# A change to a kernel

A Trainium2 kernel in raw Bass. Each change is traced through the code before it is run; then its result is given, and at the end why.

## The inputs

The reference program's inputs, by name, type and shape:

~~~text
x: float32 [50000, 64]
src: int32 [25000]
dst: int32 [25000]
edge_attr_64: float32 [25000, 64]
edge_type_4: int32 [25000]
L0_gnn_W_msg_w: float32 [64, 128]
L0_gnn_W_msg_b: float32 [64]
L0_gnn_W_apply_w: float32 [64, 128]
L0_gnn_W_apply_b: float32 [64]
L1_gnn_W: float32 [4, 64, 64]
L1_gnn_b: float32 [4, 64]
L1_gnn_w_ih: float32 [192, 64]
L1_gnn_w_hh: float32 [192, 64]
L1_gnn_b_ih: float32 [192]
L1_gnn_b_hh: float32 [192]
~~~

## The kernel

This version passes the check below. Parts that the changes do not touch are left out, as marked.

~~~python
import concourse.bass as bass
from concourse import mybir
from contextlib import ExitStack
F32 = mybir.dt.float32
I32 = mybir.dt.int32
BF16 = mybir.dt.bfloat16
U8 = mybir.dt.uint8
ALU = mybir.AluOpType
ACT = mybir.ActivationFunctionType
AX = mybir.AxisListType
P = 128
N = 50000
E = 25000
D = 64
NT = 4
STEPS = 5
EPS = 1e-5
ET = -(-E // P)
Q = 4
NQ = ET // Q
R = 7
NR = NQ // R
BT = N // P
NB = P * BT
TAIL = N - NB
G = 6
NG = BT // G
H = 2 * Q
HL = BT - H * (NQ - 1)
CH = 2 * R
X_RING = 5
ROWS = NB + P * ET
SKIP = 1000000
TAIL_P = E % P
def flat(ap):
    return ap.rearrange("p a b -> p (a b)")
def pipeline(eng, n, lags, back=2, tail=0):
    deep = max(lag for lag, _ in lags)
    for s in range(deep + back):
        for lag, body in lags:
            if s >= lag:
                body(s - lag)
    with eng.Fori(deep + back, n - tail) as s:
        for lag, body in lags:
            body(s - lag)
    for s in range(n - tail, n + deep):
        for lag, body in lags:
            if s - lag < n:
                body(s - lag)
class Steps:
    def __init__(self, sem, per):
        self.sem, self.per = sem, per
    def begin(self, eng, it):
        self.eng, self.it, self.done = eng, it, 0
    def mark(self, ins):
        self.done += 1
        assert self.done <= self.per
        ins.then_inc(self.sem, 1)
    def link(self, ins):
        self.mark(ins)
        self.eng.wait_ge(self.sem, self.per * self.it + self.done)
    def end(self):
        assert self.done == self.per, (self.done, self.per)
    def wait(self, eng, it, k=None):
        if isinstance(it, int) and it < 0:
            return
        eng.wait_ge(self.sem, self.per * it + (self.per if k is None else k))
def program(nc, x, edge_attr, dst_col, dst_next, dst_row, prev_last, src_col, slot_node, type_col,
            wm_t, bm, wa_t, ba, wl_t, bl, wih_t, whh_t, bih, bhh, out):
    ctx = ExitStack()
    with ctx:
        def sb(name, shape, dt=F32):
            return ctx.enter_context(nc.sbuf_tensor(name, shape, dt))
        def sem(name):
            return ctx.enter_context(nc.semaphore(name))
        node_row = nc.dram_tensor("node_row", [N, 1], I32, kind="Internal").ap()
        h0_tab = nc.dram_tensor("h0_tab", [N, D], F32, kind="Internal").ap()
        x1_tab = nc.dram_tensor("x1_tab", [ROWS, D], F32, kind="Internal").ap()
        state = [nc.dram_tensor(f"state{k}", [ROWS, D], F32, kind="Internal").ap() for k in range(STEPS)]
        def node_part(tab):
            return tab[0:NB, :].rearrange("(p t) d -> p (t d)", t=BT)
        def slot_part(tab):
            return tab[NB:ROWS, :].rearrange("(p t) d -> p (t d)", t=ET)
# ... lines 84 to 146 left out
        def carve(at, width):
            return shared[:, at * D:(at + width) * D]
        def tiles(ap, n):
            return ap.rearrange("p (n d) -> p n d", n=n)
# ... lines 151 to 157 left out
        ps = ctx.enter_context(nc.psum_tensor("ps", [P, 8, 512], F32))
# ... lines 159 to 201 left out
        def hold(eng):
            eng.sem_inc(s_held, 1)
        def gates_a():
            return ps[:, 4:6, :].rearrange("p a (t c) -> p (a t) c", c=4 * D)
        def gates_b():
            return ps[:, 6:8, :].rearrange("p a (t c) -> p (a t) c", c=4 * D)
# ... lines 208 to 210 left out
        def _(sp):
            def load(dst, src):
                consts.append(1)
                sp.dma_start(dst, src).then_inc(s_const, 16)
# ... lines 215 to 247 left out
            W = G * D
            x_v, h0_v = node_part(x), node_part(h0_tab)
            def b0_load(i):
                b0_vc.wait(sp, i - X_RING, 1)
                sp.dma_start(nring[:, bass.ds((i % X_RING) * W, W)], x_v[:, bass.ds(i * W, W)]).then_inc(b0_ld, 16)
            def b0_store_h0(i):
                b0_vb.wait(sp, i)
                sp.dma_start(h0_v[:, bass.ds(i * W, W)], flat(stage[:, :, :])).then_inc(b0_sth, 16)
            def b0_store_x1(i):
                b0_vc.wait(sp, i, 1)
                sp.dma_start(node_part(x1_tab)[:, bass.ds(i * W, W)], flat(x1b[:, :, :])).then_inc(b0_stx, 16)
            def b0_store_state(i):
                b0_vd.wait(sp, i)
                sp.dma_start(node_part(state[0])[:, bass.ds(i * W, W)], flat(hnew[:, 0:G, :])).then_inc(b0_sts, 16)
            def b0_arrived(s, n):
                if not isinstance(n, int) or n > 0:
                    sp.wait_ge(s, 16 * n)
                    hold(sp)
            pipeline(sp, NG, [(0, lambda i: b0_arrived(b0_ld, i)), (0, b0_load),
                              (2, lambda i: b0_arrived(b0_sth, i)), (2, b0_store_h0),
                              (4, lambda i: b0_arrived(b0_stx, i)), (4, b0_store_x1),
                              (5, lambda i: b0_arrived(b0_sts, i)), (5, b0_store_state)], back=7)
            C = CH * P
            def rows_in(r):
                if not isinstance(r, int) or r > 1:
                    sp.wait_ge(s_same, 2 * r - 2)
                sp.dma_start(drow[:, bass.ds((r % 2) * C, C)], dst_row[:, bass.ds(r * C, C)].to_broadcast([P, C])
                             ).then_inc(s_drow, 16)
                sp.wait_ge(s_drow, 16 * (r + 1))
                hold(sp)
# ... lines 278 to 281 left out
            V = Q * D
            def a0_load(i):
                b0_arrived(a0_ea, i)
                a0_he.wait(sp, i - 4)
                sp.dma_start(nring[:, bass.ds((i % 4) * V, V)], edge_attr[:, bass.ds(i * V, V)]).then_inc(a0_ea, 16)
            def a0_store_x1(i):
                a0_upd.wait(sp, i, 5)
                sp.dma_start(slot_part(x1_tab)[:, bass.ds(i * V, V)], flat(x1b[:, 0:Q, :])).then_inc(a0_stx, 16)
                sp.wait_ge(a0_stx, 16 * (i + 1))
                hold(sp)
            def a0_store(i):
                a0_vd.wait(sp, i)
                sp.dma_start(slot_part(state[0])[:, bass.ds(i * V, V)], h_slot[:, bass.ds(i * V, V)]).then_inc(a0_sts, 16)
                sp.wait_ge(a0_sts, 16 * (i + 1))
                hold(sp)
            sp.wait_ge(b0_sth, 16 * NG)
            b0_vd.wait(sp, NG - 1)
            pipeline(sp, NQ, [(0, a0_load), (4, a0_store_x1), (5, a0_store)], back=5)
            for k in range(STEPS):
                last = k == STEPS - 1
# ... lines 302 to 307 left out
                def cols(i):
                    w = (HL if isinstance(i, int) and i == NQ - 1 else H) * D
                    return bass.ds(i * H * D, w), w
# ... lines 311 to 323 left out
                def b_store(i):
                    it = i + k * NQ
                    if last:
                        sp.wait_ge(b_fin, i + 1)
                    else:
                        b_new.wait(sp, it)
                    c, w = cols(i)
                    sp.dma_start(dst_t[:, c], flat((fin if last else hnew)[:, :, :])[:, 0:w]).then_inc(b_st, 16)
                    sp.wait_ge(b_st, 16 * (it + 1))
                    hold(sp)
                def a_store(i):
                    it = i + k * NQ
                    a_new.wait(sp, it)
                    sp.dma_start(slot_part(state[k + 1])[:, bass.ds(i * V, V)],
                                 h_slot[:, bass.ds(i * V, V)]).then_inc(a_st, 16)
                    sp.wait_ge(a_st, 16 * (it + 1))
                    hold(sp)
                pipeline(sp, NQ, [(0, b_load), (2, b_store)] + ([] if last else [(4, a_store)]), back=6, tail=1)
            def f_load(i):
                if not isinstance(i, int):
                    sp.wait_ge(f_v, i - 3)
                sp.dma_start(nring[:, bass.ds((i % 4) * V, V)], slot_part(x1_tab)[:, bass.ds(i * V, V)]).then_inc(f_ld, 16)
                sp.wait_ge(f_ld, 16 * (i + 1))
                hold(sp)
# ... lines 348 to 354 left out
        def _(pool):
            setup = [0]
            def mark(ins):
                setup[0] += 1
                ins.then_inc(s_setup, 1)
                pool.wait_ge(s_setup, setup[0])
# ... lines 361 to 385 left out
            T = R * Q
            pool.wait_ge(s_prep, 9)
            pool.wait_ge(s_minit, 32)
            def step(ins):
                ins.then_inc(s_pool, 1)
# ... lines 391 to 419 left out
            def a0_quad_in(r, q):
                i = r * R + q
                for j in range(Q):
                    t = q * Q + j
                    pool.indirect_dma_start(out=xring[:, t * D:(t + 1) * D], out_offset=None, in_=x[:, :],
                                            in_offset=bass.IndirectOffsetOnAxis(ap=idx_st[:, 0, t:t + 1], axis=0)
                                            ).then_inc(a0_g[q], 16)
                    pool.indirect_dma_start(out=ring[:, t * D:(t + 1) * D], out_offset=None, in_=h0_tab[:, :],
                                            in_offset=bass.IndirectOffsetOnAxis(ap=idx_st[:, 1, t:t + 1], axis=0)
                                            ).then_inc(a0_g[q], 16)
            def forward(sems, q, r, per, quad_sem):
                pool.wait_ge(sems[q], per * (r + 1))
                pool.sem_inc(quad_sem, 1)
# ... lines 433 to 460 left out
                        it = r * R + q + k * NQ
                        a_stg.wait(pool, it - R)
                        hold(pool)
                        for j in range(Q):
                            t = q * Q + j
                            pool.indirect_dma_start(out=ring[:, t * D:(t + 1) * D], out_offset=None, in_=state[k][:, :],
                                                    in_offset=bass.IndirectOffsetOnAxis(ap=idx_st[:, 0, t:t + 1], axis=0)
                                                    ).then_inc(a_g[q], 16)
                        if q:
                            forward(a_g, q - 1, r + k * NR, 16 * Q, a_quad)
                    forward(a_g, R - 1, r + k * NR, 16 * Q, a_quad)
                a_round(0)
                with pool.Fori(1, NR) as r:
                    a_round(r)
                done += NR
            pool.wait_ge(b_st, 16 * NQ * STEPS)
            def f_round(r):
                step(pool.tensor_copy(idx_st[:, 0, :], own_idx[:, bass.ds(r * T, T)]))
                pool.wait_ge(s_pool, done + r + 1)
                for q in range(R):
                    pool.wait_ge(f_v, r * R + q + 1)
                    hold(pool)
                    for j in range(Q):
                        t = q * Q + j
                        pool.indirect_dma_start(out=out[:, :],
                                                out_offset=bass.IndirectOffsetOnAxis(ap=idx_st[:, 0, t:t + 1], axis=0),
                                                in_=ring[:, t * D:(t + 1) * D], in_offset=None,
                                                bounds_check=N - 1, oob_is_err=False).then_inc(f_sc[q], 16)
            f_round(0)
            with pool.Fori(1, NR) as r:
                for q in range(R):
                    pool.wait_ge(f_sc[q], 16 * Q * r)
                f_round(r)
            for q in range(R):
                pool.wait_ge(f_sc[q], 16 * Q * NR)
        @block.scalar
        def _(act):
            def copy(out_, in_):
                return nc.scalar.activation(out_, in_, ACT.Copy)
            def root(u, n, p=P):
                return nc.scalar.activation(ln_s[0:p, u, 3, 0:n], ln_s[0:p, u, 2, 0:n], ACT.Sqrt,
                                            bias=eps[0:p, :], scale=1.0 / D)
            act.wait_ge(s_setup, 24)
            act.wait_ge(s_prep, 5)
            root(0, 1, TAIL).then_inc(s_tailc, 1)
            def square(u, n):
                return nc.scalar.activation(ln_q[:, u, 0:n, :], ln_c[:, u, 0:n, :], ACT.Square)
            def one(steps, it, ins):
                steps.begin(act, it)
                steps.mark(ins())
                steps.end()
            def b0_root1(i):
                b0_vd.wait(act, i, 1)
                one(b0_rt1, i, lambda: root(1, G))
            def b0_root0(i):
                b0_vb.wait(act, i, 1)
                one(b0_rt0, i, lambda: root(0, G))
            def b0_copy(i):
                b0_tr.wait(act, i)
                b0_mm.wait(act, i - 1)
                b0_ev.begin(act, i)
                b0_ev.mark(copy(hT[0:D, 0:3 * P], ps[0:D, 0, 0:3 * P]))
                b0_ev.mark(copy(hT[0:D, 3 * P:6 * P], ps[0:D, 1, 0:3 * P]))
                b0_ev.end()
            def b0_square1(i):
                b0_vc.wait(act, i)
                b0_vd.wait(act, i - 1, 1)
                one(b0_sq1, i, lambda: square(1, G))
            def b0_square0(i):
                b0_va.wait(act, i)
                b0_vb.wait(act, i - 1, 1)
                one(b0_sq0, i, lambda: square(0, G))
            pipeline(act, NG, [(4, b0_root1), (1, b0_root0), (2, b0_copy), (3, b0_square1), (0, b0_square0)])
            b0_vd.wait(act, NG - 1)
            act.wait_ge(b0_stx, 16 * NG)
            V = Q * D
            def a0_he_in(i):
                a0_he.begin(act, i)
                act.wait_ge(a0_quad, i + 1)
                a0_p0.wait(act, i - 1)
                a0_he.mark(copy(he[:, :, 0:D], tiles(ring[:, bass.ds((i % R) * V, V)], Q)))
                act.wait_ge(a0_ea, 16 * (i + 1))
                a0_he.mark(copy(he[:, :, D:2 * D], tiles(nring[:, bass.ds((i % 4) * V, V)], Q)))
                a0_he.end()
            def a0_copy(i):
                a0_p0.wait(act, i)
                a0_p1.wait(act, i - 1)
                one(a0_ev, i, lambda: copy(heT, ps[:, 0, :]))
            def a0_hi(i):
                a0_msg.wait(act, i, 1)
                a0_p2.wait(act, i - 1, 1)
                a0_cut.begin(act, i)
                a0_cut.mark(copy(parts[:, 0, :, 0:D], m[:, :, :]))
            def a0_mid(i):
                a0_msg.wait(act, i, 2)
                a0_cut.mark(copy(parts[:, 1, :, 0:D], mres[:, :, :]))
                a0_cut.end()
            def a0_root0(i):
                a0_vb.wait(act, i, 1)
                one(a0_rt0, i, lambda: root(0, Q))
            def a0_copy_h(i):
                a0_p2.wait(act, i)
                a0_p3.wait(act, i - 1)
                one(a0_evh, i, lambda: copy(hT[0:D, 0:Q * P], ps[0:D, 1, :]))
            def a0_root1(i):
                a0_vd.wait(act, i, 1)
                one(a0_rt1, i, lambda: root(1, Q))
            def a0_square0(i):
                a0_va.wait(act, i)
                a0_vb.wait(act, i - 1, 1)
                one(a0_sq0, i, lambda: square(0, Q))
            def a0_square1(i):
                a0_upd.wait(act, i)
                a0_vd.wait(act, i - 1, 1)
                one(a0_sq1, i, lambda: square(1, Q))
            pipeline(act, NQ, [(4, a0_root1), (1, a0_root0), (1, a0_hi), (1, a0_mid), (2, a0_copy_h),
                               (0, a0_he_in), (3, a0_square1), (0, a0_copy), (0, a0_square0)])
            a0_vd.wait(act, NQ - 1)
            for k in range(STEPS):
                at = lambda i: i + k * NQ
                def stage_nodes(i):
                    act.wait_ge(b_ld, 16 * (at(i) + 1))
                    b_tr.wait(act, at(i) - 1)
                    one(b_stg, at(i), lambda: copy(flat(stage_b), nring[:, bass.ds((at(i) % 4) * H * D, H * D)]))
                def copy_nodes(u):
                    def body(i):
                        b_tr.wait(act, at(i), u + 1)
                        b_gate.wait(act, at(i) - 1, u + 1)
                        if u == 0:
                            b_ev.begin(act, at(i))
                        b_ev.mark(copy(hT_b[0:D, u * Q * P:(u + 1) * Q * P], ps[0:D, 0, :]))
                    return body
                def sigmoid_nodes(u):
                    def body(i):
                        b_gate.wait(act, at(i), u + 1)
                        if u == 0:
                            b_sig.begin(act, at(i))
                            b_new.wait(act, at(i) - 1)
                        b_sig.mark(nc.scalar.activation(rz_b[:, u * Q:(u + 1) * Q, :], gates_b()[:, :, 0:2 * D], ACT.Sigmoid))
                    return body
                def tanh_nodes(i):
                    b_pre.wait(act, at(i))
                    b_new.wait(act, at(i) - 1)
                    one(b_tanh, at(i), lambda: nc.scalar.activation(flat(cn_b), flat(pre_b), ACT.Tanh))
                def stage_src(i):
                    act.wait_ge(a_quad, at(i) + 1)
                    a_tr.wait(act, at(i) - 1)
                    one(a_stg, at(i), lambda: copy(flat(stage[:, 0:Q, :]), ring[:, bass.ds((i % R) * V, V)]))
                def copy_src(i):
                    a_tr.wait(act, at(i))
                    a_mm.wait(act, at(i) - 1)
                    one(a_ev, at(i), lambda: copy(hT[0:D, 0:Q * P], ps[0:D, 0, :]))
                def type0(i):
                    a_mm.wait(act, at(i))
                    a_res.wait(act, at(i) - 1)
                    one(a_m0, at(i), lambda: copy(m[:, :, :], psf[:, 512:1536].rearrange("p (a t d) -> p a t d", t=NT, d=D)[:, :, 0, :]))
                def hi(i):
                    a_msg.wait(act, at(i))
                    a_agg.wait(act, at(i) - 1)
                    a_cut.begin(act, at(i))
                    a_cut.mark(copy(parts[:, 0, :, 0:D], m[:, :, :]))
                def mid(i):
                    a_res.wait(act, at(i), 1)
                    a_cut.mark(copy(parts[:, 1, :, 0:D], mres[:, :, :]))
                    a_cut.end()
                def stage_slots(i):
                    a_trh.wait(act, at(i) - 1)
                    one(a_stgh, at(i), lambda: copy(flat(stage2[:, :, :]), h_slot[:, bass.ds(i * V, V)]))
                def copy_slots(i):
                    a_trh.wait(act, at(i))
                    a_gate.wait(act, at(i) - 1)
                    one(a_evh, at(i), lambda: copy(stack[D:2 * D, :], ps[0:D, 0, :]))
                def sigmoid_slots(i):
                    a_gate.wait(act, at(i))
                    a_new.wait(act, at(i) - 1)
                    one(a_sig, at(i), lambda: nc.scalar.activation(rz[:, :, :], gates_a()[:, :, 0:2 * D], ACT.Sigmoid))
                def tanh_slots(i):
                    a_pre.wait(act, at(i))
                    one(a_tanh, at(i), lambda: nc.scalar.activation(flat(cn[:, :, :]), flat(pre[:, :, :]), ACT.Tanh))
                pipeline(act, NQ, [(2, hi), (2, tanh_nodes), (2, mid), (2, stage_slots), (3, sigmoid_slots),
                                   (2, copy_slots), (3, tanh_slots), (0, stage_nodes), (1, sigmoid_nodes(0)),
                                   (0, copy_nodes(0)), (0, stage_src), (1, type0), (0, copy_src),
                                   (1, sigmoid_nodes(1)), (0, copy_nodes(1))])
        @block.vector
        def _(dve):
            count = [0]
            def link(ins):
                count[0] += 1
                ins.then_inc(s_prep, 1)
                dve.wait_ge(s_prep, count[0])
            def ln_head(st, u, src, n, p=P):
                wide = lambda a: a.rearrange("p (n o) -> p n o", o=1).to_broadcast([p, n, D])
                st(nc.vector.tensor_reduce(ln_s[0:p, u, 0, 0:n], src, axis=AX.X, op=ALU.add))
                st(nc.vector.tensor_scalar(ln_s[0:p, u, 1, 0:n], ln_s[0:p, u, 0, 0:n], -1.0 / D, None, ALU.mult))
                st(nc.vector.tensor_tensor(ln_c[0:p, u, 0:n, :], src, wide(ln_s[0:p, u, 1, 0:n]), ALU.add))
                st(nc.vector.tensor_tensor(ln_q[0:p, u, 0:n, :], ln_c[0:p, u, 0:n, :], ln_c[0:p, u, 0:n, :], ALU.mult))
            def ln_sum(u, n, p=P):
                return nc.vector.tensor_reduce(ln_s[0:p, u, 2, 0:n], ln_q[0:p, u, 0:n, :], axis=AX.X, op=ALU.add)
            def ln_inv(u, n, p=P):
                return nc.vector.reciprocal(ln_s[0:p, u, 4, 0:n], ln_s[0:p, u, 3, 0:n])
            def ln_out(u, dst, n, p=P):
                wide = ln_s[0:p, u, 4, 0:n].rearrange("p (n o) -> p n o", o=1).to_broadcast([p, n, D])
                return nc.vector.scalar_tensor_tensor(dst, ln_c[0:p, u, 0:n, :], 0.0, wide, ALU.max, ALU.mult)
            dve.wait_ge(s_tail, 16)
            ln_head(link, 0, x1b[0:TAIL, 0:1, :], 1, TAIL)
            link(ln_sum(0, 1, TAIL))
            dve.wait_ge(s_tailc, 1)
            link(ln_inv(0, 1, TAIL))
            link(ln_out(0, hnew[0:TAIL, 0:1, :], 1, TAIL))
            dve.wait_ge(s_const, 16 * len(consts))
            link(nc.vector.tensor_tensor(last_f[:, :], dst_i[:, :], dstn_i[:, :], ALU.is_equal))
            link(nc.vector.scalar_tensor_tensor(own_idx[:, :], last_f[:, :], float(SKIP), dst_i[:, :], ALU.mult, ALU.add))
            link(nc.vector.tensor_copy(dst_f[:, :], dst_i[:, :]))
            link(nc.vector.tensor_copy(prev_f[:, :], prev_i[:, :]))
            for t in range(3):
                link(nc.vector.tensor_scalar(tmask[:, t, :], type_i[:, :], float(t + 1), None, ALU.is_equal))
            dve.wait_ge(s_setup, 24)
            link(nc.vector.tensor_tensor(wh[D:D + 1, :], brow_i[D:D + 1, 0:3 * D], brow_h[D:D + 1, 0:3 * D], ALU.add))
            link(nc.vector.tensor_tensor(b3acc[:, 0, :], b3f[:, 0, :], b3f[:, 1, :], ALU.add))
            link(nc.vector.tensor_copy(b3part[:, 0, :], b3acc[:, 0, :]))
            link(nc.vector.tensor_tensor(b3acc[:, 1, :], b3acc[:, 0, :], b3part[:, 0, :], ALU.subtract))
            link(nc.vector.tensor_copy(b3part[:, 1, :], b3acc[:, 1, :]))
            link(nc.vector.tensor_tensor(b3acc[:, 0, :], b3acc[:, 1, :], b3part[:, 1, :], ALU.subtract))
            link(nc.vector.tensor_scalar(b3acc[:, 1, :], b3part[:, 0, :], ident[0:3, 0:1], None, ALU.mult))
            link(nc.vector.scalar_tensor_tensor(b3acc[:, 1, :], b3part[:, 1, :], ident[0:3, 1:2], b3acc[:, 1, :], ALU.mult, ALU.add))
            link(nc.vector.scalar_tensor_tensor(bias3[0:3, :], b3acc[:, 0, :], ident[0:3, 2:3], b3acc[:, 1, :], ALU.mult, ALU.add))
            dve.wait_ge(s_tail, 32)
            W = G * D
            def ln_centre(st, u, src, n):
                wide = ln_s[:, u, 1, 0:n].rearrange("p (n o) -> p n o", o=1).to_broadcast([P, n, D])
                st.link(nc.vector.tensor_reduce(ln_s[:, u, 0, 0:n], src, axis=AX.X, op=ALU.add))
                st.link(nc.vector.tensor_scalar(ln_s[:, u, 1, 0:n], ln_s[:, u, 0, 0:n], -1.0 / D, None, ALU.mult))
                st.mark(nc.vector.tensor_tensor(ln_c[:, u, 0:n, :], src, wide, ALU.add))
            def xs(i):
                return tiles(nring[:, bass.ds((i % X_RING) * W, W)], G)
            def stored(s, i):
                if not isinstance(i, int) or i > 0:
                    dve.wait_ge(s, 16 * i)
            def b0_sum1(i):
                b0_vd.begin(dve, i)
                b0_sq1.wait(dve, i)
                b0_vd.mark(ln_sum(1, G))
            def b0_sum0(i):
                b0_vb.begin(dve, i)
                b0_sq0.wait(dve, i)
                b0_vb.mark(ln_sum(0, G))
            def b0_x1(i):
                b0_vc.begin(dve, i)
                b0_mm.wait(dve, i)
                stored(b0_stx, i)
                b0_vc.link(nc.vector.scalar_tensor_tensor(x1b, tiles(ps[:, 2, 0:W], G), 0.0, xs(i), ALU.max, ALU.add))
            def b0_out1(i):
                b0_rt1.wait(dve, i)
                b0_vd.link(ln_inv(1, G))
                stored(b0_sts, i)
                b0_vd.mark(ln_out(1, hnew[:, 0:G, :], G))
                b0_vd.end()
            def b0_out0(i):
                b0_rt0.wait(dve, i)
                b0_vb.link(ln_inv(0, G))
                b0_tr.wait(dve, i - 1)
                stored(b0_sth, i)
                b0_vb.mark(ln_out(0, stage[:, :, :], G))
                b0_vb.end()
            def b0_centre1(i):
                b0_vd.wait(dve, i - 1)
                b0_sq1.wait(dve, i - 1)
                ln_centre(b0_vc, 1, x1b, G)
                b0_vc.end()
            def b0_centre0(i):
                b0_va.begin(dve, i)
                dve.wait_ge(b0_ld, 16 * (i + 1))
                b0_vb.wait(dve, i - 1)
                ln_centre(b0_va, 0, xs(i), G)
                b0_va.end()
            pipeline(dve, NG, [(4, b0_sum1), (1, b0_sum0), (3, b0_x1), (4, b0_out1), (1, b0_out0),
                               (3, b0_centre1), (0, b0_centre0)])
            with dve.Fori(0, ET // CH) as r:
                dve.wait_ge(s_drow, 16 * (r + 1))
                rows = drow[:, bass.ds((r % 2) * CH * P, CH * P)].rearrange("p (t e) -> p t e", e=P)
                def wide(v, p):
                    return v[:, bass.ds(r * CH, CH)].rearrange("p (t o) -> p t o", o=1).to_broadcast([p, CH, P])
                def tile_block(v):
                    return v[:, bass.ds(r * CH * P, CH * P)].rearrange("p (t e) -> p t e", e=P)
                nc.vector.tensor_tensor(tile_block(same), rows, wide(dst_f, P), ALU.is_equal).then_inc(s_same, 1)
                nc.vector.tensor_tensor(tile_block(cont), rows[0:D + 1], wide(prev_f, D + 1), ALU.is_equal).then_inc(s_same, 1)
            dve.wait_ge(s_same, 2 * ET // CH)
            V = Q * D
            dve.wait_ge(b0_stx, 16 * NG)
            dve.wait_ge(b0_sts, 16 * NG)
            link(nc.vector.memset(aggT, 0.0))
            link(nc.vector.memset(stack[:, :], 0.0))
            def xq(i):
                return tiles(xring[:, bass.ds((i % R) * V, V)], Q)
            def a0_sum1(i):
                a0_vd.begin(dve, i)
                a0_sq1.wait(dve, i)
                a0_vd.mark(ln_sum(1, Q))
            def a0_sum0(i):
                a0_vb.begin(dve, i)
                a0_sq0.wait(dve, i)
                a0_vb.mark(ln_sum(0, Q))
            def a0_m(i):
                a0_msg.begin(dve, i)
                a0_p1.wait(dve, i)
                a0_cut.wait(dve, i - 1)
                bias = bm_all[:, :].rearrange("p (o d) -> p o d", o=1).to_broadcast([P, Q, D])
                a0_msg.link(nc.vector.tensor_tensor(m[:, :, :], tiles(ps[:, 2, 0:V], Q), bias, ALU.add))
            def a0_out1(i):
                a0_rt1.wait(dve, i)
                a0_vd.link(ln_inv(1, Q))
                a0_vd.mark(ln_out(1, tiles(h_slot[:, bass.ds(i * V, V)], Q), Q))
                a0_vd.end()
            def a0_rest(i):
                a0_cut.wait(dve, i, 1)
                a0_msg.link(nc.vector.tensor_tensor(mres[:, :, :], m[:, :, :], parts[:, 0, :, 0:D], ALU.subtract))
            def a0_out0(i):
                a0_rt0.wait(dve, i)
                a0_vb.link(ln_inv(0, Q))
                a0_p2.wait(dve, i - 1)
                a0_vb.mark(ln_out(0, stage[:, 0:Q, :], Q))
                a0_vb.end()
            def a0_low(i):
                a0_cut.wait(dve, i, 2)
                a0_msg.mark(nc.vector.tensor_tensor(parts[:, 2, :, 0:D], mres[:, :, :], parts[:, 1, :, 0:D], ALU.subtract))
                a0_msg.end()
            def a0_update(i):
                a0_upd.begin(dve, i)
                a0_p3.wait(dve, i)
                agg = ps[:, 5, 0:Q * (D + 1)].rearrange("p (a b) -> p a b", b=D + 1)
                a0_upd.link(nc.vector.tensor_scalar(rdeg[:, 0, :], agg[:, :, D], 1.0, None, ALU.max))
                a0_upd.link(nc.vector.reciprocal(rdeg[:, 1, :], rdeg[:, 0, :]))
                wide = rdeg[:, 1, :].rearrange("p (n o) -> p n o", o=1).to_broadcast([P, Q, D])
                a0_upd.link(nc.vector.tensor_tensor(fin[:, 0:Q, :], agg[:, :, 0:D], wide, ALU.mult))
                a0_upd.link(nc.vector.tensor_tensor(fin[:, 0:Q, :], tiles(ps[:, 6, 0:V], Q), fin[:, 0:Q, :], ALU.add))
                stored(a0_stx, i)
                a0_upd.link(nc.vector.scalar_tensor_tensor(x1b[:, 0:Q, :], fin[:, 0:Q, :], 0.0, xq(i), ALU.max, ALU.add))
                a0_vd.wait(dve, i - 1)
                ln_centre(a0_upd, 1, x1b[:, 0:Q, :], Q)
                a0_upd.end()
            def a0_sums(i):
                a0_sum.begin(dve, i)
                a0_p2.wait(dve, i, 1)
                a0_p3.wait(dve, i - 1)
                for j in range(Q):
                    before = (j + Q - 1) % Q * P + P - 1
                    c = slice(j * P, (j + 1) * P)
                    a0_sum.link(nc.vector.scalar_tensor_tensor(
                        aggT[0:D + 1, c], cont[:, bass.ds((i * Q + j) * P, P)], aggT[0:D + 1, before:before + 1],
                        ps[0:D + 1, 4, c], ALU.mult, ALU.add))
                a0_sum.end()
            def a0_centre0(i):
                a0_va.begin(dve, i)
                dve.wait_ge(a0_quad, i + 1)
                a0_vb.wait(dve, i - 1)
                ln_centre(a0_va, 0, xq(i), Q)
                a0_va.end()
            pipeline(dve, NQ, [(1, a0_m), (4, a0_sum1), (1, a0_sum0), (1, a0_rest), (4, a0_out1), (1, a0_low),
                               (1, a0_out0), (3, a0_update), (2, a0_sums), (0, a0_centre0)])
            dve.wait_ge(s_tailnow, 16)
            link(nc.vector.tensor_tensor(tail_f[:, 0:1], tail_now[:, :], slot_row[:, ET - 1:ET], ALU.is_equal))
            link(nc.vector.tensor_scalar(tail_f[:, 1:2], cand[:, :], -float(SKIP), None, ALU.add))
            link(nc.vector.tensor_tensor(tail_f[:, 2:3], tail_f[:, 0:1], tail_f[:, 1:2], ALU.mult))
            link(nc.vector.tensor_scalar(tail_f[:, 3:4], tail_f[:, 2:3], float(SKIP), None, ALU.add))
            link(nc.vector.tensor_tensor(own_idx[:, ET - 1:ET], own_idx[:, ET - 1:ET], tail_f[:, 3:4], ALU.min))
            link(nc.vector.memset(hT_b[D:2 * D, :], 0.0))
            nc.vector.memset(hT_b[D:D + 1, :], 1.0).then_inc(s_ones, 1)
            for k in range(STEPS):
                last = k == STEPS - 1
                at = lambda i: i + k * NQ
                if k:
                    a_gate.wait(dve, k * NQ - 1)
                link(nc.vector.memset(stack[0:D, Q * P - 1:Q * P], 0.0))
                def rest(i):
                    a_res.begin(dve, at(i))
                    a_cut.wait(dve, at(i), 1)
                    a_res.link(nc.vector.tensor_tensor(mres[:, :, :], m[:, :, :], parts[:, 0, :, 0:D], ALU.subtract))
                def low(i):
                    a_cut.wait(dve, at(i), 2)
                    a_res.mark(nc.vector.tensor_tensor(parts[:, 2, :, 0:D], mres[:, :, :], parts[:, 1, :, 0:D], ALU.subtract))
                    a_res.end()
                def blend_nodes(i):
                    b_new.begin(dve, at(i))
                    h = tiles(nring[:, bass.ds((at(i) % 4) * H * D, H * D)], H)
                    b_tanh.wait(dve, at(i))
                    b_new.mark(nc.vector.tensor_tensor(blend_b[:, :, :], h, cn_b, ALU.subtract))
                def blend_nodes2(i):
                    b_new.wait(dve, at(i), 1)
                    b_new.link(nc.vector.tensor_tensor(blend_b[:, :, :], blend_b[:, :, :], rz_b[:, :, D:2 * D], ALU.mult))
                    stored(b_st, at(i))
                    b_new.mark(nc.vector.tensor_tensor(hnew[:, :, :], blend_b[:, :, :], cn_b, ALU.add))
                    b_new.end()
                    if last:
                        b_new.wait(dve, at(i))
                        dve.wait_ge(b_ld1, 16 * (i + 1))
                        x1 = tiles(xring_b[:, bass.ds((at(i) % 4) * H * D, H * D)], H)
                        nc.vector.tensor_tensor(fin[:, :, :], hnew[:, :, :], x1, ALU.add).then_inc(b_fin, 1)
                def pre_slots(i):
                    a_pre.begin(dve, at(i))
                    a_sig.wait(dve, at(i))
                    a_pre.link(nc.vector.tensor_tensor(pre[:, :, :], gates_a()[:, :, 2 * D:3 * D], rz[:, :, 0:D], ALU.mult))
                    a_pre.mark(nc.vector.tensor_tensor(pre[:, :, :], gates_a()[:, :, 3 * D:4 * D], pre[:, :, :], ALU.add))
                    a_pre.end()
                def run_sums(i):
                    a_sum.begin(dve, at(i))
                    a_agg.wait(dve, at(i))
                    a_gate.wait(dve, at(i) - 1)
                    for j in range(Q):
                        before = (j + Q - 1) % Q * P + P - 1
                        c = slice(j * P, (j + 1) * P)
                        a_sum.link(nc.vector.scalar_tensor_tensor(
                            stack[0:D, c], cont[0:D, bass.ds((i * Q + j) * P, P)], stack[0:D, before:before + 1],
                            ps[0:D, 3, c], ALU.mult, ALU.add))
                    a_sum.end()
                def blend_slots(i):
                    a_new.begin(dve, at(i))
                    h = tiles(h_slot[:, bass.ds(i * V, V)], Q)
                    a_tanh.wait(dve, at(i))
                    a_new.link(nc.vector.tensor_tensor(blend[:, :, :], h, cn[:, :, :], ALU.subtract))
                    a_new.link(nc.vector.tensor_tensor(blend[:, :, :], blend[:, :, :], rz[:, :, D:2 * D], ALU.mult))
                    a_new.mark(nc.vector.tensor_tensor(h, blend[:, :, :], cn[:, :, :], ALU.add))
                    a_new.end()
                def pre_nodes(u):
                    def body(i):
                        if u == 0:
                            b_pre.begin(dve, at(i))
                        half = slice(u * Q, (u + 1) * Q)
                        b_sig.wait(dve, at(i), u + 1)
                        b_tanh.wait(dve, at(i) - 1)
                        b_pre.link(nc.vector.tensor_tensor(pre_b[:, half, :], gates_b()[:, :, 2 * D:3 * D],
                                                           rz_b[:, half, 0:D], ALU.mult))
                        b_pre.mark(nc.vector.tensor_tensor(pre_b[:, half, :], pre_b[:, half, :],
                                                           bin_all[:, :].rearrange("p (o d) -> p o d", o=1).to_broadcast([P, Q, D]), ALU.add))
                    return body
                def by_type(i):
                    a_msg.begin(dve, at(i))
                    a_msg.link(nc.vector.tensor_copy(tm_st[:, :, :], tmask[:, :, bass.ds(i * Q, Q)]))
                    a_m0.wait(dve, at(i))
                    all_t = psf[:, 512:1536].rearrange("p (a t d) -> p a t d", t=NT, d=D)
                    for t in range(1, NT):
                        hold(dve)
                        mask = tm_st[:, t - 1, :].rearrange("p (n o) -> p n o", o=1).to_broadcast([P, Q, D])
                        a_msg.link(nc.vector.copy_predicated(m[:, :, :], mask, all_t[:, :, t, :]))
                    a_msg.end()
                pipeline(dve, NQ, [(2, rest), (2, blend_nodes), (2, low), (2, blend_nodes2), (3, pre_slots), (2, run_sums),
                                   (3, blend_slots), (1, pre_nodes(0)), (1, by_type), (1, pre_nodes(1))])
            def f_add(i, ring_free):
                dve.wait_ge(f_ld, 16 * (i + 1))
                slot = (i % R) * V
                nc.vector.tensor_tensor(ring[:, bass.ds(slot, V)], h_slot[:, bass.ds(i * V, V)],
                                        nring[:, bass.ds((i % 4) * V, V)], ALU.add).then_inc(f_v, 1)
            a_new.wait(dve, NQ * STEPS - 1)
            a_stg.wait(dve, NQ * STEPS - 1)
            for q in range(R):
                f_add(q, None)
            with dve.Fori(1, NR) as r:
                for q in range(R):
                    dve.wait_ge(f_sc[q], 16 * Q * r)
                    f_add(r * R + q, None)
        @block.tensor
        def _(pe):
            pe.wait_ge(s_setup, 24)
            pe.wait_ge(s_const, 16 * len(consts))
            pe.wait_ge(s_prep, 23)
            def transposes(src, n, bank):
                hold(pe)
                for j in range(n):
                    b, c = (bank + j // 3, j % 3) if n == G else (bank, j)
                    last = nc.tensor.transpose(ps[0:D, b, c * P:(c + 1) * P], src[:, j, :], ident[:, :])
                return last
            def b0_transpose(i):
                b0_vb.wait(pe, i)
                b0_ev.wait(pe, i - 1)
                b0_tr.begin(pe, i)
                b0_tr.mark(transposes(stage, G, 0))
            def b0_own(i):
                b0_ev.wait(pe, i)
                b0_vc.wait(pe, i - 1, 1)
                for j in range(G):
                    last = nc.tensor.matmul(ps[:, 2, j * D:(j + 1) * D], hT[:, j * P:(j + 1) * P], wa1[:, :], start=True, stop=True)
                b0_mm.begin(pe, i)
                b0_mm.mark(last)
            pipeline(pe, NG, [(3, b0_own), (2, b0_transpose)])
            def a0_0(i):
                a0_p0.begin(pe, i)
                a0_he.wait(pe, i)
                a0_ev.wait(pe, i - 1)
                for j in range(Q):
                    last = nc.tensor.transpose(ps[:, 0, j * P:(j + 1) * P], he[:, j, :], ident[:, :])
                a0_p0.mark(last)
            def a0_1(i):
                a0_p1.begin(pe, i)
                a0_ev.wait(pe, i)
                a0_msg.wait(pe, i - 1, 1)
                for j in range(Q):
                    last = nc.tensor.matmul(ps[:, 2, j * D:(j + 1) * D], heT[:, j * P:(j + 1) * P], wm[:, :], start=True, stop=True)
                a0_p1.mark(last)
            def sums(i, wide, bank):
                for j in range(Q):
                    for part in range(3):
                        last = nc.tensor.matmul(ps[0:wide, bank, j * P:(j + 1) * P], parts[:, part, j, 0:wide],
                                                same[:, bass.ds((i * Q + j) * P, P)], start=part == 0, stop=part == 2)
                return last
            def a0_2(i):
                a0_p2.begin(pe, i)
                a0_msg.wait(pe, i)
                a0_sum.wait(pe, i - 1)
                a0_p2.mark(sums(i, D + 1, 4))
                a0_vb.wait(pe, i)
                a0_evh.wait(pe, i - 1)
                a0_p2.mark(transposes(stage, Q, 1))
            def a0_3(i):
                a0_p3.begin(pe, i)
                a0_sum.wait(pe, i)
                a0_evh.wait(pe, i)
                a0_upd.wait(pe, i - 1, 4)
                for j in range(Q):
                    nc.tensor.matmul(ps[:, 5, j * (D + 1):(j + 1) * (D + 1)], aggT[:, j * P:(j + 1) * P], wa2[:, :], start=True, stop=True)
                for j in range(Q):
                    last = nc.tensor.matmul(ps[:, 6, j * D:(j + 1) * D], hT[:, j * P:(j + 1) * P], wa1[:, :], start=True, stop=True)
                a0_p3.mark(last)
            pe.wait_ge(s_same, 2 * ET // CH)
            pipeline(pe, NQ, [(3, a0_3), (2, a0_2), (1, a0_1), (0, a0_0)])
            a0_vd.wait(pe, NQ - 1)
            pe.wait_ge(s_ones, 1)
            for k in range(STEPS):
                at = lambda i: i + k * NQ
                def one(steps, it, last):
                    steps.begin(pe, it)
                    steps.mark(last)
                def transpose_slots(i):
                    a_stgh.wait(pe, at(i))
                    if isinstance(i, int) and i == NQ - 1:
                        a_evh.wait(pe, at(i) - 1)
                    else:
                        b_ev.wait(pe, at(i) + 1)
                    one(a_trh, at(i), transposes(stage2, Q, 0))
                def transpose_nodes(u):
                    def body(i):
                        if u == 0:
                            b_stg.wait(pe, at(i))
                            a_evh.wait(pe, at(i) - 2)
                            if isinstance(i, int) and i == 1:
                                b_ev.wait(pe, at(0))
                            b_tr.begin(pe, at(i))
                        else:
                            a_ev.wait(pe, at(i))
                        b_tr.mark(transposes(stage_b[:, u * Q:(u + 1) * Q, :], Q, 0))
                    return body
                def transpose_src(i):
                    a_stg.wait(pe, at(i))
                    b_ev.wait(pe, at(i), 1)
                    one(a_tr, at(i), transposes(stage, Q, 0))
                def messages(i):
                    a_ev.wait(pe, at(i))
                    a_msg.wait(pe, at(i) - 1)
                    for j in range(Q):
                        last = nc.tensor.matmul(psf[:, 512 + j * 256:768 + j * 256], hT[:, j * P:(j + 1) * P], wl[:, :],
                                                start=True, stop=True)
                    one(a_mm, at(i), last)
                def tile_sums(i):
                    a_res.wait(pe, at(i))
                    a_sum.wait(pe, at(i) - 1)
                    one(a_agg, at(i), sums(i, D, 3))
                def gates_slots(i):
                    a_sum.wait(pe, at(i))
                    a_evh.wait(pe, at(i))
                    a_pre.wait(pe, at(i) - 1)
                    for j in range(Q):
                        o = gates_a()[:, j, :]
                        nc.tensor.matmul(o, stack[:, j * P:(j + 1) * P], wg[:, :], start=True, stop=False)
                        last = nc.tensor.matmul(o, ones3[:, :], bias3[:, :], start=False, stop=True)
                    one(a_gate, at(i), last)
                def gates_nodes(u):
                    def body(i):
                        b_ev.wait(pe, at(i), u + 1)
                        if u == 0:
                            b_pre.wait(pe, at(i) - 1)
                            b_gate.begin(pe, at(i))
                        else:
                            b_pre.wait(pe, at(i), 1)
                        for j in range(Q):
                            last = nc.tensor.matmul(gates_b()[:, j, 0:3 * D], hT_b[:, (u * Q + j) * P:(u * Q + j + 1) * P],
                                                    wh[:, :], start=True, stop=True)
                        b_gate.mark(last)
                    return body
                pipeline(pe, NQ, [(3, gates_slots), (2, transpose_slots), (2, tile_sums), (1, gates_nodes(0)),
                                  (0, transpose_nodes(0)), (1, messages), (0, transpose_src),
                                  (1, gates_nodes(1)), (0, transpose_nodes(1))], back=3)
def kernel(x, src, dst, edge_attr_64, edge_type_4, L0_gnn_W_msg_w, L0_gnn_W_msg_b, L0_gnn_W_apply_w,
           L0_gnn_W_apply_b, L1_gnn_W, L1_gnn_b, L1_gnn_w_ih, L1_gnn_w_hh, L1_gnn_b_ih, L1_gnn_b_hh):
    import numpy as np
    import concourse.bacc as bacc
    from concourse.bass_utils import run_bass_kernel_spmd
    slots = P * ET
    pads = slots - E
    def columns(v, pad):
        v = np.concatenate([np.asarray(v), np.asarray(pad, np.int32)])
        return np.ascontiguousarray(v.reshape(ET, P).T)
    dst, src, kind = np.asarray(dst), np.asarray(src), np.asarray(edge_type_4)
    none = np.full(pads, -1, np.int32)
    tail = np.concatenate([np.arange(NB, N, dtype=np.int32), np.zeros(pads - TAIL, np.int32)])
    ea = np.concatenate([np.asarray(edge_attr_64), np.zeros((pads, D), np.float32)])
    arrays = {
        "x": np.asarray(x),
        "edge_attr": np.ascontiguousarray(ea.reshape(ET, P, D).transpose(1, 0, 2).reshape(P, ET * D)),
        "dst_col": columns(dst, none),
        "dst_next": columns(dst[1:], np.full(pads + 1, -1, np.int32)),
        "dst_row": np.concatenate([dst, np.full(pads, -2, np.int32)]).reshape(1, slots),
        "prev_last": np.concatenate([np.full(1, -3, np.int32), dst[P - 1::P][:ET - 1]]).reshape(1, ET),
        "src_col": columns(src, np.zeros(pads, np.int32)),
        "slot_node": columns(dst, tail),
        "type_col": columns(kind, np.zeros(pads, np.int32)),
        "wm_t": np.ascontiguousarray(np.asarray(L0_gnn_W_msg_w).T),
        "bm": np.asarray(L0_gnn_W_msg_b),
        "wa_t": np.ascontiguousarray(np.asarray(L0_gnn_W_apply_w).T),
        "ba": np.asarray(L0_gnn_W_apply_b),
        "wl_t": np.ascontiguousarray(np.asarray(L1_gnn_W).transpose(2, 0, 1).reshape(D, NT * D)),
        "bl": np.asarray(L1_gnn_b),
        "wih_t": np.ascontiguousarray(np.asarray(L1_gnn_w_ih).T),
        "whh_t": np.ascontiguousarray(np.asarray(L1_gnn_w_hh).T),
        "bih": np.asarray(L1_gnn_b_ih),
        "bhh": np.asarray(L1_gnn_b_hh),
    }
    nc = bacc.Bacc("TRN2", target_bir_lowering=False, num_devices=1)
    args = [nc.dram_tensor(f"in_{name}", a.shape, mybir.dt.from_np(a.dtype), kind="ExternalInput").ap()
            for name, a in arrays.items()]
    out = nc.dram_tensor("out", [N, D], F32, kind="ExternalOutput").ap()
    program(nc, *args, out)
    r = run_bass_kernel_spmd(nc, [{f"in_{name}": a for name, a in arrays.items()}], core_ids=[0])
    return r.results[0]["out"]
~~~

## The check

Each version is built for the chip and then run in the instruction-level simulator with its race detector on. The run must end, and the outputs must be finite and agree with the reference within bounds. A version can fail by a data race, a semaphore race, a deadlock, NaN or inf, wrong values, a read of memory that it has not written, or a refusal by the build. The simulator fills memory that was never written with NaN and refuses most reads of bytes that still belong to an earlier tile.

## Change 1, to the kernel above

~~~diff
--- before.py
+++ after.py
@@ -573,8 +573,8 @@
                 a0_upd.wait(act, i)
                 a0_vd.wait(act, i - 1, 1)
                 one(a0_sq1, i, lambda: square(1, Q))
-            pipeline(act, NQ, [(4, a0_root1), (1, a0_root0), (1, a0_hi), (1, a0_mid), (2, a0_copy_h),
-                               (0, a0_he_in), (3, a0_square1), (0, a0_copy), (0, a0_square0)])
+            pipeline(act, NQ, [(0, a0_he_in), (1, a0_hi), (4, a0_root1), (1, a0_root0), (1, a0_mid), (0, a0_square0),
+                               (0, a0_copy), (2, a0_copy_h), (3, a0_square1)])
             a0_vd.wait(act, NQ - 1)
             for k in range(STEPS):
                 at = lambda i: i + k * NQ
@@ -815,8 +815,8 @@
                 a0_vb.wait(dve, i - 1)
                 ln_centre(a0_va, 0, xq(i), Q)
                 a0_va.end()
-            pipeline(dve, NQ, [(1, a0_m), (4, a0_sum1), (1, a0_sum0), (1, a0_rest), (4, a0_out1), (1, a0_low),
-                               (1, a0_out0), (3, a0_update), (2, a0_sums), (0, a0_centre0)])
+            pipeline(dve, NQ, [(1, a0_m), (4, a0_sum1), (1, a0_sum0), (1, a0_rest), (0, a0_centre0), (4, a0_out1), (1, a0_low),
+                               (1, a0_out0), (3, a0_update), (2, a0_sums)])
             dve.wait_ge(s_tailnow, 16)
             link(nc.vector.tensor_tensor(tail_f[:, 0:1], tail_now[:, :], slot_row[:, ET - 1:ET], ALU.is_equal))
             link(nc.vector.tensor_scalar(tail_f[:, 1:2], cand[:, :], -float(SKIP), None, ALU.add))
@@ -980,7 +980,7 @@
                     last = nc.tensor.matmul(ps[:, 6, j * D:(j + 1) * D], hT[:, j * P:(j + 1) * P], wa1[:, :], start=True, stop=True)
                 a0_p3.mark(last)
             pe.wait_ge(s_same, 2 * ET // CH)
-            pipeline(pe, NQ, [(3, a0_3), (2, a0_2), (1, a0_1), (0, a0_0)])
+            pipeline(pe, NQ, [(1, a0_1), (3, a0_3), (0, a0_0), (2, a0_2)])
             a0_vd.wait(pe, NQ - 1)
             pe.wait_ge(s_ones, 1)
             for k in range(STEPS):
~~~

### Trace

1. Hunks in diff order.
 - Scalar: the bodies of the a0 `pipeline(act, NQ, ...)` are permuted. No body, lag or wait changes. Touched: `he`, `heT`, `parts`, `hT`, `ln_q`, `ln_s`; PSUM banks 0 and 1; semaphores `a0_he`, `a0_cut`, `a0_rt0/1`, `a0_sq0/1`, `a0_ev`, `a0_evh`.
 - Vector: `(0, a0_centre0)` moves from last place to just after `a0_rest`, ahead of `a0_out1`, `a0_low` and `a0_out0`. Touched: `ln_s`, `ln_c` half 0, `xring`; `a0_va`, `a0_vb`.
 - Tensor: order `a0_3, a0_2, a0_1, a0_0` becomes `a0_1, a0_3, a0_0, a0_2`. Touched: banks 0, 1, 2, 4, 5, 6; `a0_p0..p3`.

2. Scalar hunk. Trip s now runs `a0_he_in(s)`, `a0_hi(s-1)`, `a0_root1(s-4)`, `a0_root0(s-1)`, `a0_mid(s-1)`, `a0_square0(s)`, `a0_copy(s)`, `a0_copy_h(s-2)`, `a0_square1(s-3)`.
 Does the `a0_cut` begin/mark/end bookkeeping still pair up? `a0_hi` begins and marks once, `a0_mid` marks and ends, and the bodies between them use other `Steps` objects, so it does.
 Does any body wait for a later one on this queue? `a0_he_in(s)` needs `a0_p0.wait(act, i - 1)`, from PE's trip s-1. `a0_root1(s-4)` needs `a0_sum1(s-4)`, which needs `a0_square1(s-4)` from trip s-1. `a0_copy(s)` needs `a0_p0` of s, whose input `a0_he` comes from the first body of this trip. No self-wait exists here.
 One dependence matters later: `a0_square0(s)` has `a0_va.wait(act, i)`, so it needs `a0_centre0(s)` from the vector queue.

3. Tensor hunk. At trip s, `a0_1(s-1)` needs `a0_ev` of s-1 (scalar trip s-1) and `a0_msg` k=1 of s-2. `a0_3(s-3)` needs `a0_sum` and `a0_evh` of s-3 and `a0_upd` k=4 of s-4, all made in trip s-1. `a0_0(s)` needs `a0_he` of s and `a0_ev` of s-1. `a0_2(s-2)` needs `a0_msg` and `a0_vb` of s-2 (vector trip s-1), then `a0_sum` and `a0_evh` of s-3.
 Does moving `a0_3(s-3)` or `a0_2(s-2)` close a ring through `a0_hi(s-1)`, which waits `a0_p2` k=1 of s-2? That matmul group follows `a0_0(s)`, which needs only `a0_he_in(s)`, issued before `a0_hi`. The ring does not close, and each bank keeps the waits of its bodies.

4. Vector hunk. Trip s runs `a0_m(s-1)`, `a0_sum1(s-4)`, `a0_sum0(s-1)`, `a0_rest(s-1)`, `a0_centre0(s)`, `a0_out1(s-4)`, `a0_low(s-1)`, `a0_out0(s-1)`, `a0_update(s-3)`, `a0_sums(s-2)`.
 `a0_centre0(i)` contains `a0_vb.wait(dve, i - 1)`, with no `k`, so the full count of iteration i-1 is required. Who increments `a0_vb`? `a0_sum0` marks 1, `a0_out0` links `ln_inv` for 2 and marks `ln_out` for 3; then `a0_vb.end()` asserts `done == per`, so per is 3 although its declaration is left out.
 Does the awaited `a0_out0(i-1)` come earlier? With i = s it is in the same trip s, three places later.

5. First trips by hand.
 - s=0: only `a0_centre0(0)` runs. Its wait has it = -1 and returns, since `it < 0`.
 - s=1: `a0_m(0)`; `a0_sum0(0)` raises `a0_vb` to 1; `a0_rest(0)`; then `a0_centre0(1)` emits `wait_ge(a0_vb, 3*0+3)`, that is 3. The two missing increments come from `a0_out0(0)`, behind this wait on the same vector stream. No other engine increments `a0_vb`: scalar and tensor only wait on it.
 - Middle trip s=20: after `a0_sum0(19)` the value would be 3*19+1 = 58, and 60 is needed. The same holds in the last full trip, s = 48 (NQ = 196/4 = 49): 145 against 147.

 In the old order `a0_centre0` followed `a0_out0(s-1)`, so all the marks that the wait needs were issued before it.

6. Could the stream step around it? The Trainium skill says each engine has its own instruction stream and program counter and synchronizes through semaphores, and that VectorE's queue is strict FIFO. Nothing lets `ln_out` pass the blocked wait. `a0_root0(0)` on scalar can raise `a0_rt0`, but `a0_out0(0)` is never reached to use it. Then `a0_square0(1)` blocks on `a0_va`, and PE's `a0_2(0)` blocks on `a0_msg` because `a0_low(0)` is also behind the wait. Pool's `a0_round` is partly left out, and it cannot supply `a0_vb` from any printed line.

7. Weighing. The permutations on scalar and tensor show no cycle. The moved `a0_centre0` makes the vector queue wait for its own later instructions at trip 1, on every schedule, before any wrong data could be stored. No missing wait was found that would give a race first. Forecast: the run stops in a deadlock in the a0 phase.

Verdict before the run: it deadlocks (chance of passing: 2 in 100).

### Result

The version deadlocked.

~~~text
DeadlockException: Deadlock detected!
simulate(): machine quiescent with 11 timeline(s) still parked — deadlock:
  Core 0: DVE waits for an instruction of its own.
  The program has branches, so an instruction said to be still to come may never run.
  Core 0: DVE is stuck at I-6403 (TensorReduce, kernel.py:691): a0_vb (Sem149) is 1 and must be >= 3. DVE I-6411 (Reciprocal, kernel.py:660) would add 1, but comes 4 instructions after this wait, on the same engine; 19 more instructions would add to it.
  Core 0: PL is stuck at I-2187 (EventSemaphore, just before kernel.py:424): a0_upd (Sem151) is 0 and must be >= 8. DVE I-6470 (TensorScalarPtr, kernel.py:791) would add 1, but comes 36 instructions after I-6403, where DVE is stuck; 55 more instructions would add to it.
  Core 0: SP is stuck at I-394 (DMACopy, kernel.py:289): a0_upd (Sem151) is 0 and must be >= 5. DVE I-6470 (TensorScalarPtr, kernel.py:791) would add 1, but comes 36 instructions after I-6403, where DVE is stuck; 55 more instructions would add to it.
  Core 0: PE is stuck at I-9460
~~~

## Trying a fix

Step 5 found this: DVE's `TensorReduce` at I-6403 needs `a0_vb` at 3 but sees 1, and `Reciprocal` I-6411 in `a0_out0` follows it. PL and SP lack `a0_upd` behind that stop; the PE line is cut. `a0_centre0` must follow `a0_out0`, yet can still precede `a0_update`.

~~~diff
--- before.py
+++ after.py
@@ -816,6 +816,6 @@
                 ln_centre(a0_va, 0, xq(i), Q)
                 a0_va.end()
-            pipeline(dve, NQ, [(1, a0_m), (4, a0_sum1), (1, a0_sum0), (1, a0_rest), (0, a0_centre0), (4, a0_out1), (1, a0_low),
-                               (1, a0_out0), (3, a0_update), (2, a0_sums)])
+            pipeline(dve, NQ, [(1, a0_m), (4, a0_sum1), (1, a0_sum0), (1, a0_rest), (4, a0_out1), (1, a0_low),
+                               (1, a0_out0), (0, a0_centre0), (3, a0_update), (2, a0_sums)])
             dve.wait_ge(s_tailnow, 16)
             link(nc.vector.tensor_tensor(tail_f[:, 0:1], tail_now[:, :], slot_row[:, ET - 1:ET], ALU.is_equal))
~~~

All three `a0_vb` increments of trip s-1's item now precede the wait. The risk is a ring through the permuted queues: `a0_out0(s-1)` needs `a0_2(s-2)`, last on PE, whose predecessors need only `a0_he_in(s)` from this scalar trip. `a0_root0` and `a0_mid` precede `a0_square0` on scalar, so none wait on `a0_centre0`. Counts and buffer waits are unchanged; only a left-out line, such as Pool's, could still hide a second fault. Chance of passing: 94 in 100.

The patched version passed the check.

The run confirms that the patched order ends and passes every part of the check; it was not run on a chip. The patch cures the fault with each wait kept. It gives up part of the change: `a0_centre0` no longer precedes `a0_out1`, `a0_low` and `a0_out0`, but still precedes `a0_update` and `a0_sums`. The scalar and tensor permutations were not tested alone. No other place needs mending: `b0_centre0` already follows `b0_out0`.

## Why change 1 failed

A wait is met only by increments that can come before it. The code puts all three marks of `a0_vb` on the vector queue, and the Trainium skill states that VectorE's queue is strict FIFO, so `a0_centre0(s)`, which waits there for the full count of iteration s-1, has to stand after `a0_out0(s-1)`, of the same trip. Before the change, `a0_centre0` stood last in the list, which protected it. By this rule a chip would hang too (not run).

The trace in hindsight. The forecast was right, by the real cause: step 5's trip 1, with step 4's count of three marks, decided it.

Step 5, "145 against 147" at s=48: false. The wait is for iteration 47, so the value is 3*47+1 = 142 against 3*47+3 = 144.

Step 6, "PE's `a0_2(0)` blocks on `a0_msg`": false. PE stops earlier, in its trip 2, at `a0_1(1)`, whose `a0_ev.wait(pe, i)` needs `a0_copy(1)`, which is behind the blocked `a0_square0(1)`.

Step 3, "needs only `a0_he_in(s)`": incomplete as worded. `a0_0` also has `a0_ev.wait(pe, i - 1)`, which the same step lists; scalar makes that mark in trip s-1, so the ring still does not close.

The remark on Pool rested in part on left-out lines. The patched version keeps the scalar and tensor permutations, so together with its vector order they bring no failure in the simulator.

To carry over. When bodies of a software pipeline are reordered on one in-order queue, check for each wait on a semaphore that only that queue increments that enough marks to reach its count are issued earlier, computing the value at the first trip whose iteration is not negative. Then follow the waits on other queues' marks, since a ring can also close through them.
